# A change to a kernel

A Trainium2 kernel in raw Bass. Each change is traced through the code before it is run; then its result is given, and at the end why.

## The inputs

From the reference program:

~~~python
kernel_name = 'mk_adaln_attn_ffn_d1_seqx_r8_8cbaf1'
~~~

The reference program's inputs, by name, type and shape:

~~~text
x: float32 [128, 32, 256]
itok_B_0_7: int32 [128]
itok_B_1_198: int32 [128]
L0_cond_weights: float32 [8, 32, 32]
L0_attn_wq: float32 [256, 256]
L0_attn_wk: float32 [256, 256]
L0_attn_wv: float32 [256, 256]
L0_attn_wp: float32 [256, 256]
L0_cond2_weights: float32 [200, 32, 32]
L0_ffn_router_w: float32 [256, 16]
L0_ffn_gate_w: float32 [16, 256, 96]
L0_ffn_up_w: float32 [16, 256, 96]
L0_ffn_down_w: float32 [16, 96, 256]
~~~

## The kernel

This version passes the check below. Parts that the changes do not touch are left out, as marked.

~~~python
import concourse.bass as bass
from concourse import mybir
from contextlib import ExitStack
P = 128
BATCH, SEQ, D = 128, 32, 256
TOKENS = BATCH * SEQ
TILES = TOKENS // P
TG = 4
GROUPS = TILES // TG
GT = TG * P
BT = P // SEQ
KC = D // P
H, HD = 16, 16
HC = P // HD
VW = HD + 1
# ... lines 16 to 22 stand in the diff
LATE = EXPERT_TILES - EARLY
DEAD_ROW = E * PITCH
PACK = 6
# ... lines 26 to 38 stand in the diff
QMAX = 127.0
NEG = -1e37
C_MIN = 1e-25
STAGES = 4
Y_ROWS = TOKENS * TOPK
fp32 = mybir.dt.float32
bf16 = mybir.dt.bfloat16
i32 = mybir.dt.int32
# ... lines 47 to 49 left out
AX = mybir.AxisListType
# ... lines 51 to 53 left out
def build_in(ctx, nc, x, sub, cond, w_mix1, wq, wk, wv, wp, w_mix2, w_router, w_gate, w_up, w_down, out):
    def sb(name, shape, dt=fp32):
        return ctx.enter_context(nc.sbuf_tensor(name, shape, dt))
    def sem(name):
# ... lines 58 to 64 stand in the diff
    KX_WORDS = KC * HC * GT
    kx = [arena[:, i * KX_WORDS:(i + 1) * KX_WORDS].rearrange("p (c h t) -> p c h t", c=KC, h=HC) for i in range(2)]
    vx = sb("vx", [P, TG * BT, SLOTS, SLOTS * VW])
    ids = sb("ids", [P, 2], i32)
    bd1 = [sb(f"bd1_{i}", [P, TG, BT, SEQ]) for i in range(2)]
    bd2 = [sb(f"bd2_{i}", [P, TG, BT, SEQ]) for i in range(2)]
    w_nat = X[:, 16:24, :].rearrange("p (w o) d -> p w o d", w=4)
    w_z = X[:, 24:32, :].rearrange("p (w o) d -> p w o d", w=4)
    w_q = X[:, 12:16, :].rearrange("p t d -> p (t d)").bitcast(bf16).rearrange("p (w o d) -> p w o d", w=4, o=KC)
    wT = sb("wT", [P, 4, KC, D], bf16)
# ... lines 75 to 80 left out
    rw = sb("rw", [P, KC, SEQ])
    rt_cols = sb("rt_cols", [P, P])
    ident = sb("ident", [P, P])
# ... lines 84 to 86 left out
    before = sb("before", [P, P], bf16)
# ... lines 88 to 93 left out
    expert_no = sb("expert_no", [P, E])
# ... lines 95 to 107 left out
    xq = sb("xq", [P, KC, GT], bf16)
    oq = sb("oq", [P, KC, GT], bf16)
    s_row = sb("s_row", [P, GT])
    qT = [sb(f"qT{i}", [P, KC, GT]) for i in range(2)]
    kT = sb("kT", [P, KC, GT])
# ... lines 113 to 119 left out
    hrow = sb("hrow", [P, 2, TG, TOPK, ROW])
    hT = sb("hT", [P, KC, GT])
    top = sb("top", [P, TG, 8])
    topi = sb("topi", [P, TG, 8], u32)
    second = sb("second", [P, TG])
    ratio = sb("ratio", [P, TG])
# ... lines 126 to 140 stand in the diff
    xe = [xe_all[:, i, :] for i in range(DEEP)]
    xeT = [qT[0][:, i, 0:D].rearrange("p (c t) -> p c t", c=KC) for i in range(2)]
    sg = [kT[:, 0, i * F:(i + 1) * F] for i in range(2)]
    hh = [kT[:, 1, i * F:(i + 1) * F] for i in range(2)]
# ... lines 145 to 174 stand in the diff
    early_expert = sb("early_expert", [P, EARLY_WORDS], i32)
    late_row = sb("late_row", [P, LATE], i32)
    late_expert = sb("late_expert", [P, LATE_WORDS], i32)
    bank = [ctx.enter_context(nc.psum_tensor(f"bank{i}", [P, 512], fp32)) for i in range(8)]
    ps_a, ps_q, ps_k, ps_pt, ps_o, ps_c = bank[0], bank[1], bank[2], bank[5], bank[6], bank[7]
    ps_s = [bank[3], bank[4]]
    ps_h = [ps_c, ps_a]
    ids_in, w_in, rw_in = sem("ids_in"), sem("w_in"), sem("rw_in")
    mix_got, mix_put, bd1_in, bd2_in = [[sem(f"{n}{i}") for i in range(m)] for n, m in (("mix_got", 2), ("mix_put", 3), ("bd1_in", 2), ("bd2_in", 2))]
    x_in = [sem("x_in0"), sem("x_in1")]
    const_ok, bdz_ok, vxz_ok, zero0_ok, zero1_ok = [sem(n) for n in ("const_ok", "bdz_ok", "vxz_ok", "zero0_ok", "zero1_ok")]
    wabs_ok, am_sum, am_ok, wT_ps, wT_ok = [sem(n) for n in ("wabs_ok", "am_sum", "am_ok", "wT_ps", "wT_ok")]
    causal_ok = sem("causal_ok")
    y_ready, var_ok, rstd_ok, centred, s1_ok, z1_ok = [sem(n) for n in ("y_ready", "var_ok", "rstd_ok", "centred", "s1_ok", "z1_ok")]
    o_var_ok, o_rstd_ok, o_centred, mul_ok, sp_ok, z2_ok = [sem(n) for n in ("o_var_ok", "o_rstd_ok", "o_centred", "mul_ok", "sp_ok", "z2_ok")]
    xqT_ready, xqT_copied, srow_ready, srow_copied = [sem(n) for n in ("xqT_ready", "xqT_copied", "srow_ready", "srow_copied")]
    q_ready, q_copied, k_ready, k_scaled, v_ready, v_copied = [sem(n) for n in ("q_ready", "q_copied", "k_ready", "k_scaled", "v_ready", "v_copied")]
    kx_in, v_put, vx_in = sem("kx_in"), sem("v_put"), sem("vx_in")
    sc_ready, sc_copied, mx_ok, sub_ok, exp_ok = [sem(n) for n in ("sc_ready", "sc_copied", "mx_ok", "sub_ok", "exp_ok")]
    pT_ready, pT_copied, o_ready, o_ok = [sem(n) for n in ("pT_ready", "pT_copied", "o_ready", "o_ok")]
    oqT_ready, oqT_copied, proj_ready, x1_ok, h_ready, h_copied = [sem(n) for n in ("oqT_ready", "oqT_copied", "proj_ready", "x1_ok", "h_ready", "h_copied")]
# ... lines 196 to 210 stand in the diff
        eng.wait_ge(s, (g - lag) * per_group + nth)
    def absent(g):
        return not 0 <= g < GROUPS
# ... lines 214 to 226 left out
    with nc.Block() as block:
        @block.sync
        def _(sp):
            sp.dma_start(ids[:, 0:1], sub.unsqueeze(1)).then_inc(ids_in, 16)
            sp.dma_start(ids[:, 1:2], cond.unsqueeze(1)).then_inc(ids_in, 16)
            for i, w in enumerate((wq, wk, wv, wp)):
                sp.dma_start(w_nat[:, i], w.rearrange("(o p) d -> p o d", p=P)).then_inc(w_in, 16)
            def load_x(g):
                sp.dma_start(X[:, g * TG:(g + 1) * TG, :], x_v[:, g * TG:(g + 1) * TG, :]).then_inc(x_in[g % 2], 16)
# ... lines 236 to 275 left out
            def spread_k(g):
# ... lines 277 to 279 left out
                wait(sp, sc_ready, g, TG, TG, lag=2)
# ... lines 281 to 291 left out
            def spread_v(g):
                if absent(g):
                    return
                if g == 0:
                    sp.wait_ge(vxz_ok, 1)
                wait(sp, v_put, g, 16, 16)
# ... lines 298 to 303 stand in the diff
                load_bd1(it + 2)
# ... lines 305 to 310 stand in the diff
            E_PIECE = E // 2
            pieces = [(half_, c, e) for half_ in range(2) for c in range(KC) for e in range(0, E, E_PIECE)]
            for n, (half_, c, e) in enumerate(pieces):
                if n:
                    sp.wait_ge(gu_in, 16 * n)
                sp.dma_start(gu[:, c, e:e + E_PIECE, half_ * F:(half_ + 1) * F],
                             (w_gate, w_up)[half_][e:e + E_PIECE, c * P:(c + 1) * P, :].rearrange("e p f -> p e f")).then_inc(gu_in, 16)
            sp.wait_ge(sc_ready, TILES)
            for n in range(2):
                if n:
                    sp.wait_ge(dw_in, 16 * n)
                sp.dma_start(dw[:, n * E_PIECE:(n + 1) * E_PIECE, :], w_down[n * E_PIECE:(n + 1) * E_PIECE].rearrange("e f d -> f e d")).then_inc(dw_in, 16)
            def load_rows(k, row):
                since(sp, hh_ok, k, DEEP)
                sp.dma_start(xe[k % DEEP], routed[bass.ds(row, P), :]).then_inc(xe_in[k % DEEP], 16)
            early_regs = [sp.alloc_register(f"early_row{m}") for m in range(EARLY)]
            sp.wait_ge(early_row_ok, 1)
            sp.load(early_regs, early_row[0:1, :])
            early_rows = [sp.snap(r, donate=True, min_val=0, max_val=DEAD_ROW) for r in early_regs]
            for i in range(2):
# ... lines 331 to 338 stand in the diff
            sp.wait_ge(late_row_ok, 1)
            for i in range(LATE // ROWS_AT_ONCE):
                sp.load(late_sets[i], late_row[0:1, i * ROWS_AT_ONCE:(i + 1) * ROWS_AT_ONCE])
                late_rows = [sp.snap(r, donate=True, min_val=0, max_val=DEAD_ROW) for r in late_sets[i]]
# ... lines 343 to 350 stand in the diff
                sp.wait_ge(y_put[j], 16 * ((EXPERT_TILES - j + DEEP - 1) // DEEP))
            for q in range(FIN):
                sp.dma_start(fin[q], y_v[:, q * TF:(q + 1) * TF, :, :]).then_inc(fin_in[q], 16)
            sp.wait_ge(out_put, 16 * (TILES // TF))
        @block.gpsimd
        def _(pool):
            g_ = nc.gpsimd
            for t_, v_ in ((ident, 0.0), (ones, 1.0), (ones_b, 1.0), (before, 1.0), (seen, 1.0), (own, 1.0), (half, -0.5)):
                g_.memset(t_[tuple([slice(None)] * len(t_.shape))], v_)
            pool.drain()
            g_.affine_select(out=ident[:, :], in_=ident[:, :], compare_op=ALU.not_equal, fill=1.0, base=0, pattern=[[-1, P]], channel_multiplier=1)
            g_.affine_select(out=before[:, :], in_=before[:, :], compare_op=ALU.is_gt, fill=0.0, base=0, pattern=[[1, P]], channel_multiplier=-1)
            g_.affine_select(out=seen[:, :, :], in_=seen[:, :, :], compare_op=ALU.is_ge, fill=0.0, base=0, pattern=[[-SEQ, BT], [-1, SEQ]], channel_multiplier=1)
            g_.affine_select(out=own[:, :], in_=own[:, :], compare_op=ALU.is_ge, fill=0.0, base=0, pattern=[[-SEQ, BT]], channel_multiplier=1)
            pool.drain()
            g_.affine_select(out=own[:, :], in_=own[:, :], compare_op=ALU.is_ge, fill=0.0, base=SEQ - 1, pattern=[[SEQ, BT]], channel_multiplier=-1)
            g_.tensor_copy(ident_b[:, :], ident[:, :])
# ... lines 368 to 370 left out
            def get_mix(i):
                table = (w_mix1, w_mix2)[i].rearrange("s c d -> s (c d)")
                g_.indirect_dma_start(mix_rows[i], None, table, bass.IndirectOffsetOnAxis(ap=ids[:, i:i + 1], axis=0)).then_inc(mix_got[i], 16)
# ... lines 374 to 376 left out
                last = g_.memset(bd1[i][:, :, :, :], 0.0)
            last.then_inc(bdz_ok, 1)
            g_.memset(v_sb[:, :, :, :], 1.0)
# ... lines 380 to 407 stand in the diff
            def zero_kx1():
                pool.wait_ge(z1_ok, 1)
                g_.memset(kx[1][:, :, :, :], 0.0).then_inc(zero1_ok, 1)
            def rstd_x(g):
# ... lines 412 to 414 left out
                g_.tensor_scalar(veps[:, 0, :], mv[:, 0, :, 1], EPS, None, ALU.add)
                pool.drain()
                g_.tensor_tensor(rstd[:, 0, :], veps[:, 0, :], half[:, 0, :], ALU.pow).then_inc(rstd_ok, 1)
            def rstd_o(g):
# ... lines 419 to 421 left out
                g_.tensor_scalar(veps[:, 1, :], mv[:, 1, :, 1], EPS, None, ALU.add)
                pool.drain()
                g_.tensor_tensor(rstd[:, 1, :], veps[:, 1, :], half[:, 1, :], ALU.pow).then_inc(o_rstd_ok, 1)
            def sub_max(g, t):
                if absent(g) or g == GROUPS - 1:
                    return
                wait(pool, mx_ok, g, TG, t + 1)
                g_.tensor_tensor(sc[t % 2][:, :, :], sc[t % 2][:, :, :], mx[t % 2][:, :].unsqueeze(2).to_broadcast([P, H, SEQ]),
                                 ALU.subtract).then_inc(sub_ok, 1)
            def number(g):
# ... lines 432 to 435 left out
                slot = hrow[:, g % 2, :, :, D]
                g_.tensor_scalar(slot, slot, 2.0 * TOPK * GT, None, ALU.add).then_inc(slot_ok, 1)
            def scatter(g, t, k):
                if absent(g):
                    return
                if t == 0 and k == 0:
                    wait(pool, pos_ok, g, 1, 1)
                    wait(pool, meta_ok, g, 1, 1)
                    wait(pool, h_copied, g, 2, 2)
# ... lines 445 to 453 stand in the diff
                scatter(it - 4, 0, 1)
                if it == 0:
                    zero_kx1()
                sub_max(it - 1, 0)
                rstd_o(it - 2)
                number(it - 3)
# ... lines 460 to 467 stand in the diff
                scatter(it - 4, 3, 0)
                sub_max(it - 1, 3)
                scatter(it - 4, 3, 1)
            for it in range(GROUPS + STAGES):
                iteration(it)
            def put_rows(k, j, i, _):
# ... lines 474 to 477 left out
                g_.indirect_dma_start(y_d, bass.IndirectOffsetOnAxis(ap=di[:, n:n + 1], axis=0), ye[n], None,
                                      bounds_check=Y_ROWS - 1, oob_is_err=False).then_inc(y_put[n], 16)
# ... lines 480 to 482 left out
        def _(act):
            a_ = nc.scalar
            a_.memzero(kx[0][:, :, :, :]).then_inc(zero0_ok, 1)
            a_.memzero(vx[:, :, :, :]).then_inc(vxz_ok, 1)
            def copy_w():
                act.wait_ge(wT_ps, 1)
                for i in range(2):
                    a_.activation(wT[:, 2 * i:2 * i + 2, :, :], ps_s[i][:, :].bitcast(bf16).rearrange("p (w c o) -> p w c o", w=2, c=KC), ACT.Copy).then_inc(wT_ok, 1)
# ... lines 491 to 513 left out
            def copy_x(g, c):
# ... lines 515 to 519 left out
                a_.activation(xq[:, c, :], (ps_q, ps_k)[c][:, :], ACT.Copy, bias=-MAGIC).then_inc(xqT_copied, 1)
            def copy_o(g, c):
# ... lines 522 to 525 left out
                a_.activation(oq[:, c, :], ps_h[c][:, :], ACT.Copy, bias=-MAGIC).then_inc(oqT_copied, 1)
            def copy_srow(g):
# ... lines 528 to 531 left out
                a_.activation(s_row[:, :], ps_a[:, :], ACT.Copy).then_inc(srow_copied, 1)
            def copy_q(g, cc):
# ... lines 534 to 536 left out
                wait(act, sc_ready, g, TG, TG, lag=2)
                if g < 2:
                    act.wait_ge(mix_put[g + 1], 16)
                a_.activation(qT[g % 2][:, cc, :], ps_q[:, :], ACT.Copy).then_inc(q_copied, 1)
# ... lines 541 to 557 left out
            def copy_scores(g, t):
                if absent(g):
                    return
                wait(act, sc_ready, g, TG, t + 1)
# ... lines 562 to 565 left out
                a_.activation(sc[t % 2][:, :, :].rearrange("p h j -> p (h j)"), ps_s[t % 2][:, :], ACT.Copy).then_inc(sc_copied, 1)
# ... lines 567 to 577 left out
            def copy_pT(g, t):
# ... lines 579 to 585 left out
                a_.activation(pT[t % 2][:, :, :], ps_pt[:, :].rearrange("p (c i) -> p c i", c=SLOTS), ACT.Copy).then_inc(pT_copied, 1)
            def copy_h(g, n):
# ... lines 588 to 592 left out
                for k in range(TOPK):
                    last = a_.activation(hrow[:, g % 2, 2 * n:2 * n + 2, k, 0:D], ps_a[:, :].rearrange("p (t d) -> p t d", t=2), ACT.Copy)
                last.then_inc(h_copied, 1)
            def copy_hT(g, n):
# ... lines 597 to 601 left out
                a_.activation(hT[:, :, 2 * n * P:(2 * n + 2) * P], ps_h[n][:, :].rearrange("p (c t) -> p c t", c=KC), ACT.Copy).then_inc(hT_copied, 1)
            def copy_rtT(g):
                if absent(g):
# ... lines 605 to 613 stand in the diff
                wait(act, second_ok, g, 1, 1)
                a_.activation(ratio[:, :], second[:, :], ACT.Exp).then_inc(ratio_ok, 1)
            def iteration(it):
# ... lines 617 to 645 left out
                copy_pT(it - 1, 1)
                exp_(it - 1, 2)
                copy_q(it, 1)
# ... lines 649 to 656 stand in the diff
            a_.activation(warm[:, :], warm[:, :], ACT.Silu)
            def step(k, j, i, _):
                if not (isinstance(k, int) and k >= EXPERT_TILES):
                    since(act, xeT_ready, k, 0)
                    a_.activation(xeT[j % 2], bank[1 - j % 2][:, 0:D].rearrange("p (c t) -> p c t", c=KC), ACT.Copy).then_inc(xeT_copied, 1)
                if not (isinstance(k, int) and not 1 <= k <= EXPERT_TILES):
                    n = (j + 1) % 2
                    since(act, gu_ready, k, 1)
                    since(act, hh_ok, k, 3)
                    a_.activation(sg[n], bank[2 + n][:, 0:F], ACT.Silu).then_inc(silu_ok, 1)
                if not (isinstance(k, int) and k < 3):
# ... lines 668 to 670 left out
                    a_.activation(ye[n], bank[6 + n % 2][:, 0:D], ACT.Copy).then_inc(ye_copied, 1)
            for k in range(EXPERT_TILES + LAG):
                step(k, k % DEEP, k // DEEP, None)
            for q in range(FIN):
                act.wait_ge(fin_ok, q + 1)
                act.dma_start(out_v[:, q * TF:(q + 1) * TF, :], X[:, q * TF:(q + 1) * TF, :]).then_inc(out_put, 16)
        @block.vector
        def _(dve):
            v = nc.vector
            dve.wait_ge(w_in, 64)
            v.tensor_reduce(wabs[:, :], w_nat[:, :, :, :], AX.XY, ALU.add, apply_absolute_value=True).then_inc(wabs_ok, 1)
# ... lines 682 to 722 left out
            def step_x(g):
# ... lines 724 to 731 left out
                v.scalar_tensor_tensor(out=s_v[:, :], in0=amax[:, 0, :], scalar=am_neg[:, 2:3], in1=rstd[:, 0, :], op0=ALU.mult, op1=ALU.mult).then_inc(s1_ok, 1)
# ... lines 733 to 756 left out
            def scale_k(g, cc):
# ... lines 758 to 762 left out
                v.tensor_tensor(kT[:, cc, :], ps_k[:, :], s_row[:, :], ALU.mult).then_inc(k_scaled, 1)
            def row_max(g, t):
# ... lines 765 to 771 left out
                v.tensor_reduce(mx[t % 2][:, :], sc[t % 2][:, :, :], AX.X, ALU.max).then_inc(mx_ok, 1)
                if g == GROUPS - 1:
                    dve.drain()
                    v.tensor_tensor(sc[t % 2][:, :, :], sc[t % 2][:, :, :], mx[t % 2][:, :].unsqueeze(2).to_broadcast([P, H, SEQ]),
                                    ALU.subtract).then_inc(sub_ok, 1)
            def norm_o(g, t):
# ... lines 778 to 785 left out
                v.tensor_tensor(o_sb[:, t, :].rearrange("p (h r) -> p h r", r=HD), o[:, :, 0:HD], rs[:, :].unsqueeze(2).to_broadcast([P, H, HD]),
                                ALU.mult).then_inc(o_ok, 1)
# ... lines 788 to 804 left out
            def rivals(g):
# ... lines 806 to 811 left out
                v.tensor_tensor(second[:, :], top[:, :, 1], top[:, :, 0], ALU.subtract).then_inc(second_ok, 1)
            def route(g):
# ... lines 814 to 822 left out
                v.tensor_tensor(both[:, :, :], hot[:, :, 0, :], hot[:, :, 1, :], ALU.add).then_inc(both_ok, 1)
            def choose(g):
# ... lines 825 to 834 left out
                v.tensor_tensor(meta[:, :, 1, 1], ratio[:, :], meta[:, :, 0, 1], ALU.mult).then_inc(meta_ok, 1)
            def place(g):
# ... lines 837 to 839 left out
                v.tensor_tensor(pos[:, :, :], ps_a[:, 0:TG * E].rearrange("p (t e) -> p t e", e=E),
                                filled[:, :].unsqueeze(1).to_broadcast([P, TG, E]), ALU.add)
                dve.drain()
                v.tensor_tensor(filled[:, :], filled[:, :], ps_a[:, TG * E:(TG + 1) * E], ALU.add).then_inc(rank_used, 1)
                v.tensor_tensor(posh[:, :, :, :], hot[:, :, :, :], pos[:, :, :].unsqueeze(2).to_broadcast([P, TG, TOPK, E]), ALU.mult)
                dve.drain()
                with nc.allow_low_precision(reason="one whole number below 2**24 and zeros"):
                    v.tensor_reduce(posi[g % 2][:, :, :], posh[:, :, :, :], AX.X, ALU.add).then_inc(pos_ok, 1)
            def see():
                dve.wait_ge(const_ok, 1)
                v.tensor_tensor(seen[:, :, :], seen[:, :, :], own[:, :].unsqueeze(2).to_broadcast([P, BT, SEQ]), ALU.mult)
                dve.drain()
                v.tensor_reduce(causal[:, :], seen[:, :, :].rearrange("p b j -> p j b"), AX.X, ALU.add)
                dve.drain()
                v.tensor_scalar(causal_b[:, :], causal[:, :], 1.0, -NEG, ALU.subtract, ALU.mult).then_inc(causal_ok, 1)
            def early_count():
                dve.drain()
                v.scalar_tensor_tensor(out=full[:, :], in0=expert_no[:, :], scalar=-float(PITCH), in1=filled[:, :], op0=ALU.mult, op1=ALU.add)
            def running(first):
                for n, step_ in enumerate((1, 2, 4, 8)):
                    dve.drain()
                    v.tensor_tensor(cum[(n + 1) % 2][:, E // 2:], cum[n % 2][:, E // 2:], cum[n % 2][:, E // 2 - step_:E // 2 + E - step_], ALU.add)
                    if n == 0:
# ... lines 863 to 903 stand in the diff
                stats1(it, 1)
                norm_o(it - 2, 2)
                moments_x(it)
                if it == 0:
                    see()
                stats_o(it - 2, 2)
# ... lines 910 to 915 stand in the diff
                row_max(it - 1, 0)
                rivals(it - 3)
# ... lines 918 to 931 left out
                if it == GROUPS + 1:
                    early_table()
                residual(it - 2, 0)
                norm_o(it - 1, 1)
            for it in range(GROUPS + STAGES):
# ... lines 937 to 968 stand in the diff
                    since(dve, silu_ok, k, 1)
                    v.scalar_tensor_tensor(out=hh[n % 2], in0=sg[n % 2], scalar=xe[n][:, D + 1:D + 2], in1=bank[2 + n % 2][:, F:2 * F], op0=ALU.mult, op1=ALU.mult)
                    put_before(dve, j, i, 1)
                    v.tensor_copy(di[:, n:n + 1], xe[n][:, D:D + 1]).then_inc(hh_ok, 1)
                if not (isinstance(k, int) and not 2 <= k <= EXPERT_TILES + 1):
                    n = j % 2
                    since(dve, hhT_ready, k, 2)
                    since(dve, ye_ready, k, 4)
                    if k == TABLE_STEP:
                        v.tensor_copy(late_row[0:1, :], bank[4 + n][0:1, P:P + LATE]).then_inc(late_row_ok, 1)
                        v.tensor_copy(late_expert[0:1, :], bank[4 + n][0:1, 2 * P:2 * P + LATE_WORDS]).then_inc(late_expert_ok, 1)
                    v.tensor_copy(hhT[n], bank[4 + n][0:F, 0:P]).then_inc(hhT_copied, 1)
            for k in range(EXPERT_TILES + LAG):
                step(k, k % DEEP, k // DEEP, None)
                late_table(k)
            for q in range(FIN):
                dve.wait_ge(fin_in[q], 16)
                xq_ = X[:, q * TF:(q + 1) * TF, :]
                v.tensor_tensor(xq_, xq_, fin[q][:, :, 0, :], ALU.add)
                dve.drain()
                v.tensor_tensor(xq_, xq_, fin[q][:, :, 1, :], ALU.add).then_inc(fin_ok, 1)
        @block.tensor
        def _(pe):
            t_ = nc.tensor
            def keep_busy(n):
                for _ in range(n):
                    t_.matmul(ps_pt[:, :], ones_b[:, :], ones_b[:, :].unsqueeze(1).to_broadcast([P, TG, P]), start=True, stop=True)
# ... lines 996 to 998 left out
            t_.matmul(bank[0][:, 0:4], ones[:, :], wabs[:, :], start=True, stop=True).then_inc(am_sum, 1)
            keep_busy(12)
            def transpose_w():
                pe.wait_ge(am_ok, 1)
                for i in range(4):
                    ps = ps_s[i // 2][:, :].bitcast(bf16).rearrange("p (w c o) -> p w c o", w=2, c=KC)
# ... lines 1005 to 1084 left out
            def scores(g, t):
# ... lines 1086 to 1102 left out
                last.then_inc(sc_ready, 1)
# ... lines 1104 to 1163 left out
            def router(g):
# ... lines 1165 to 1169 left out
                for c in range(KC):
                    for t in range(TG):
                        last = t_.matmul(ps_c[t * SEQ:(t + 1) * SEQ, 0:P], rw[:, c, :], hT[:, c, t * P:(t + 1) * P], start=(c == 0), stop=(c == KC - 1))
                last.then_inc(rtT_ready, 1)
            def transpose_r(g):
# ... lines 1175 to 1177 left out
                t_.transpose(ps_c[:, P:2 * P], rt_cols[:, :], ident[:, :]).then_inc(rt_ready, 1)
            def rank(g):
# ... lines 1180 to 1186 left out
                for k in range(1, TG):
                    t_.matmul(ps_a[:, k * E:TG * E], ones_b[:, :], m[:, 0:(TG - k) * E], start=(k == 1), stop=False, skip_group_check=True)
                t_.matmul(ps_a[:, 0:TG * E], before[:, :], m, start=False, stop=True, skip_group_check=True)
# ... lines 1190 to 1195 stand in the diff
                mix1(it, 1)
                if it == 0:
                    transpose_w()
# ... lines 1199 to 1224 left out
                transpose_o(it - 2, 1)
                transpose_p(it - 1, 1)
                project_q(it, 1)
# ... lines 1228 to 1233 stand in the diff
                iteration(it)
            pe.wait_ge(gu_in, 16 * 8)
            pe.wait_ge(dw_in, 16 * 2)
            early_regs = [pe.alloc_register(f"early_experts{m}") for m in range(EARLY_WORDS)]
            late_regs = [pe.alloc_register(f"late_experts{m}") for m in range(LATE_WORDS)]
            pe.wait_ge(early_expert_ok, 1)
            pe.load(early_regs, early_expert[0:1, :])
            words = [[pe.snap(r, min_val=0, max_val=E ** PACK - 1) for r in early_regs], None]
            def late_words():
                pe.wait_ge(late_expert_ok, 1)
                pe.load(late_regs, late_expert[0:1, :])
                words[1] = [pe.snap(r, min_val=0, max_val=E ** PACK - 1) for r in late_regs]
            def expert(k):
                part, m = (0, k) if k < EARLY else (1, k - EARLY)
                return (words[part][m // PACK] // E ** (m % PACK)) % E
            def step(k):
                j, i = k % DEEP, k // DEEP
                if k < EXPERT_TILES:
                    pe.wait_ge(xe_in[j], 16 * i + 16)
                    if k == 1:
                        pe.wait_ge(rank_used, GROUPS)
                    for c in range(KC):
                        last = t_.transpose(bank[1 - j % 2][:, c * P:(c + 1) * P], xe[j][:, c * P:(c + 1) * P], ident[:, :])
                    last.then_inc(xeT_ready, 1)
                if not (isinstance(k, int) and not 1 <= k <= EXPERT_TILES):
                    n = (j + 1) % 2
                    since(pe, xeT_copied, k, 1)
                    for c in range(KC):
                        last = t_.matmul(bank[2 + n][:, 0:2 * F], xeT[n][:, c, :], gu[:, c, bass.ds(expert(k - 1), 1), :].rearrange("p o f -> p (o f)"), start=(c == 0), stop=(c == KC - 1))
                    last.then_inc(gu_ready, 1)
                if not (isinstance(k, int) and not 2 <= k <= EXPERT_TILES + 1):
                    n = j % 2
                    since(pe, hh_ok, k, 2)
                    if k == TABLE_STEP:
                        pe.wait_ge(late_table_ok, 1)
                        t_.transpose(bank[4 + n][:, P:2 * P], row_of[:, 0:1].to_broadcast([P, P]), ident[:, :])
                        t_.matmul(bank[4 + n][:, 2 * P:2 * P + LATE_WORDS], which[:, 0:1].to_broadcast([P, P]), packing[:, :], start=True, stop=True)
                    t_.transpose(bank[4 + n][0:F, 0:P], hh[n], ident[:, :]).then_inc(hhT_ready, 1)
                if not (isinstance(k, int) and k < 3):
                    n = (j + 1) % 2
                    since(pe, hhT_copied, k, 3)
                    since(pe, ye_copied, k, 5)
                    t_.matmul(bank[6 + n][:, 0:D], hhT[n], dw[:, bass.ds(expert(k - LAG), 1), :].rearrange("p o d -> p (o d)"), start=True, stop=True).then_inc(ye_ready, 1)
# ... lines 1277 to 1282 left out
def kernel(**inputs):
# ... lines 1284 to 1288 left out
    for name in _INS:
        a = _np.ascontiguousarray(inputs[name])
        arrays[f"in_{name}"] = a
        args.append(nc.dram_tensor(f"in_{name}", a.shape, mybir.dt.from_np(a.dtype), kind="ExternalInput").ap())
    args.append(nc.dram_tensor("out_x", (BATCH, SEQ, D), fp32, kind="ExternalOutput").ap())
# ... lines 1294 to 1296 left out
~~~

## The check

Each version is built for the chip and then run in the instruction-level simulator with its race detector on. The run must end, and the outputs must be finite and agree with the reference within bounds. A version can fail by a data race, a semaphore race, a deadlock, NaN or inf, wrong values, a read of memory that it has not written, or a refusal by the build. The simulator fills memory that was never written with NaN and refuses most reads of bytes that still belong to an earlier tile.

## Change 1, to the kernel above

~~~diff
--- before.py
+++ after.py
@@ -16,7 +16,8 @@
 SLOTS = 4
 E, F, TOPK = 16, 96, 2
 ROW = D + 2
-PITCH = TOKENS + P
+LEAD = P
+PITCH = LEAD + TOKENS
 EXPERT_TILES = (TOKENS * TOPK + E * (P - 1)) // P
 EARLY_GROUPS = 5
 EARLY = -(-(EARLY_GROUPS * GT * TOPK - E * (P - 1)) // P)
@@ -26,13 +27,13 @@
 EARLY_WORDS = -(-EARLY // PACK)
 LATE_WORDS = -(-LATE // PACK)
 ROWS_AT_ONCE = 9
+LEADS = 3
 TABLE_STEP = 8
 LATE_WORDS_STEP = EARLY - 2
 LAG = 3
 DEEP = 8
 TF = 2
 FIN = TILES // TF
-PADS = 16
 EPS = 1e-5
 AMAX_MIN = 1e-5 * EPS ** 0.5
 MAGIC = 1.5 * 2.0 ** 23
@@ -58,7 +59,7 @@
         return ctx.enter_context(nc.semaphore(name))
     mix_d = [nc.dram_tensor(f"mix{i}_d", [BATCH, SEQ * SEQ], fp32, kind="Internal").ap() for i in range(2)]
     v_d = nc.dram_tensor("v_d", [GT, H * VW], fp32, kind="Internal").ap()
-    routed = nc.dram_tensor("routed", [E * PITCH + P, ROW], fp32, kind="Internal").ap()
+    routed = nc.dram_tensor("routed", [DEAD_ROW + P, ROW], fp32, kind="Internal").ap()
     y_d = nc.dram_tensor("y_d", [Y_ROWS, D], fp32, kind="Internal").ap()
     X = sb("X", [P, TILES, D])
     arena = sb("arena", [P, 2 * KC * HC * GT])
@@ -126,15 +127,14 @@
     hot = sb("hot", [P, TG, TOPK, E])
     both = sb("both", [P, TG, E], bf16)
     den = sb("den", [P, TG])
-    filled = sb("filled", [P, E])
+    filled_all = sb("filled", [P, E + 1])
+    filled = filled_all[:, 0:E]
     pos = sb("pos", [P, TG, E])
     posh = sb("posh", [P, TG, TOPK, E])
     posi = [sb(f"posi{i}", [P, TG, TOPK], i32) for i in range(2)]
-    GU_WORDS, DW_WORDS, PAD_WORDS = KC * E * 2 * F, E * D, PADS * ROW
+    GU_WORDS, DW_WORDS = KC * E * 2 * F, E * D
     gu = arena[:, 0:GU_WORDS].rearrange("p (c e f) -> p c e f", c=KC, e=E)
     dw = arena[0:F, GU_WORDS:GU_WORDS + DW_WORDS].rearrange("p (e d) -> p e d", e=E)
-    PAD_AT = GU_WORDS + DW_WORDS
-    pad = arena[:, PAD_AT:PAD_AT + PAD_WORDS].rearrange("p (k r) -> p k r", r=ROW)
     FIN_WORDS = TF * TOPK * D
     fin = [arena[:, i * FIN_WORDS:(i + 1) * FIN_WORDS].rearrange("p (t k d) -> p t k d", t=TF, k=TOPK) for i in range(FIN)]
     xe_all = sb("xe", [P, DEEP, ROW])
@@ -145,30 +145,23 @@
     hhT = [sc[i][:, :, :].rearrange("p h j -> p (h j)")[0:F, 0:P] for i in range(2)]
     ye = [cen[:, i // TG, i % TG, :] for i in range(DEEP)]
     di = sb("di", [P, DEEP], i32)
-    eighth = sb("eighth", [P, E])
-    pad_at = sb("pad_at", [P, 3])
-    pad_no = sb("pad_no", [P, PADS])
-    pad_i = sb("pad_i", [P, 1], i32)
-    sel = sb("sel", [P, E])
     cnt = sb("cnt", [P, E])
     cum = [sb(f"cum{i}", [P, E // 2 + E]) for i in range(2)]
-    tile_no = sb("tile_no", [P, EARLY])
-    tile_of = sb("tile_of", [P, 1])
-    past = sb("past", [P, EARLY, E])
-    skip = sb("skip", [P, EARLY, E])
-    ek_all = sb("ek_all", [P, EARLY_WORDS, PACK])
-    ek = ek_all[:, :, :].rearrange("p w i -> p (w i)")[:, 0:EARLY]
-    place_of = sb("place_of", [P, PACK])
+    tile_no = sb("tile_no", [P, 1])
+    tile_row = sb("tile_row", [P, 1])
+    blank = sb("blank", [P, ROW])
     full = sb("full", [P, E])
     taken = sb("taken", [P, E + 1])
     early_of = sb("early_of", [P, E + 1])
-    jump = sb("jump", [P, E])
-    late_no = sb("late_no", [P, E])
+    jump = [sb(f"jump{i}", [P, E]) for i in range(2)]
     late_jump = sb("late_jump", [P, E])
-    late_past = sb("late_past", [P, E])
-    late_skip = sb("late_skip", [P, E])
+    reach = sb("reach", [P, E])
+    past = sb("past", [P, E])
+    skip = sb("skip", [P, E])
+    stop = sb("stop", [P, E])
     base_row = sb("base_row", [P, 1])
     row_of = sb("row_of", [P, 1])
+    last_row = sb("last_row", [P, 1])
     which = sb("which", [P, 1])
     packing = sb("packing", [P, LATE_WORDS])
     early_row = sb("early_row", [P, EARLY], i32)
@@ -196,15 +189,14 @@
     hT_ready, hT_copied, rtT_ready, rtT_copied, rt_ready, second_ok, rt_read, ratio_ok, both_ok, meta_ok, slot_ok, rank_ready, rank_used, pos_ok = [
         sem(n) for n in ("hT_ready", "hT_copied", "rtT_ready", "rtT_copied", "rt_ready", "second_ok", "rt_read", "ratio_ok", "both_ok", "meta_ok", "slot_ok", "rank_ready", "rank_used", "pos_ok")]
     scattered = [sem(f"scattered{i}") for i in range(2)]
-    gu_in, dw_in, pad_ok, padi_ok, padded, early_row_ok, early_expert_ok, late_table_ok, late_row_ok, late_expert_ok = [
-        sem(n) for n in ("gu_in", "dw_in", "pad_ok", "padi_ok", "padded", "early_row_ok", "early_expert_ok", "late_table_ok", "late_row_ok", "late_expert_ok")]
+    gu_in, dw_in, blank_ok, led_in, early_table_ok, early_table_out, early_row_ok, early_expert_ok, late_table_ok, late_row_ok, late_expert_ok = [
+        sem(n) for n in ("gu_in", "dw_in", "blank_ok", "led_in", "early_table_ok", "early_table_out", "early_row_ok", "early_expert_ok", "late_table_ok", "late_row_ok", "late_expert_ok")]
     xe_in = [sem(f"xe_in{i}") for i in range(DEEP)]
     y_put = [sem(f"y_put{i}") for i in range(DEEP)]
     xeT_ready, xeT_copied, gu_ready, silu_ok, hh_ok, hhT_ready, hhT_copied, ye_ready, ye_copied = [
         sem(n) for n in ("xeT_ready", "xeT_copied", "gu_ready", "silu_ok", "hh_ok", "hhT_ready", "hhT_copied", "ye_ready", "ye_copied")]
     fin_in = [sem(f"fin_in{i}") for i in range(FIN)]
     fin_ok, out_put = sem("fin_ok"), sem("out_put")
-    pad_slot_ok, dead_put = sem("pad_slot_ok"), sem("dead_put")
     def wait(eng, s, g, per_group, nth, lag=0):
         if isinstance(g, int) and g < lag:
             return
@@ -298,6 +290,11 @@
                 wait(sp, o_ready, g, TG, TG, lag=1)
                 for s in range(SLOTS):
                     sp.dma_start(vx[s * SEQ:(s + 1) * SEQ, :, s, :], v_slots[s]).then_inc(vx_in, 16)
+            def lead_in(n):
+                if n == 0:
+                    sp.wait_ge(blank_ok, 1)
+                for e in range(n * LEADS, min((n + 1) * LEADS, E + 1)):
+                    sp.dma_start(routed[e * PITCH:e * PITCH + LEAD, :], blank[:, :]).then_inc(led_in, 16)
             def iteration(it):
                 put_v(it - 1)
                 spread_v(it - 1)
@@ -305,6 +302,8 @@
                 load_bd2(it - 1)
                 next_x(it + 2)
                 spread_k(it)
+                if 1 <= it < GROUPS:
+                    lead_in(it - 1)
             for it in range(GROUPS + STAGES):
                 iteration(it)
             sp.wait_ge(sc_ready, TILES - TG)
@@ -331,8 +330,6 @@
                 sp.wait_ge(scattered[i], 16 * TG * TOPK * ((EARLY_GROUPS + 1 - i) // 2))
             for k in range(DEEP):
                 load_rows(k, early_rows[k])
-            sp.wait_ge(pad_slot_ok, 1)
-            sp.dma_start(routed[DEAD_ROW:DEAD_ROW + P, :].rearrange("(p k) r -> p (k r)", k=PADS), pad[0:P // PADS, :, :].rearrange("p k r -> p (k r)")).then_inc(dead_put, 16)
             for k in range(DEEP, EARLY):
                 load_rows(k, early_rows[k])
             late_sets = [[sp.alloc_register(f"late_row{i}_{m}") for m in range(ROWS_AT_ONCE)] for i in range(LATE // ROWS_AT_ONCE)]
@@ -343,8 +340,7 @@
                 if i == 0:
                     for i_ in range(2):
                         sp.wait_ge(scattered[i_], 16 * TOPK * TILES // 2)
-                    sp.wait_ge(padded, 16)
-                    sp.wait_ge(dead_put, 16)
+                    sp.wait_ge(led_in, 16 * (E + 1))
                 for m in range(ROWS_AT_ONCE):
                     load_rows(EARLY + i * ROWS_AT_ONCE + m, late_rows[m])
             for j in range(DEEP):
@@ -380,28 +376,21 @@
             for i in range(2):
                 last = g_.memset(bd2[i][:, :, :, :], 0.0)
             last.then_inc(bdz_ok, 1)
-            g_.iota(pad_no[:, :], [[1, PADS]], base=Y_ROWS, channel_multiplier=0, allow_small_or_imprecise_dtypes=True)
-            g_.iota(pad_at[:, 0:1], [[0, 1]], base=0, channel_multiplier=PADS, allow_small_or_imprecise_dtypes=True)
-            g_.iota(tile_no[:, :], [[1, EARLY]], base=0, channel_multiplier=0, allow_small_or_imprecise_dtypes=True)
-            g_.iota(tile_of[:, :], [[0, 1]], base=0, channel_multiplier=1, allow_small_or_imprecise_dtypes=True)
+            g_.iota(tile_no[:, :], [[0, 1]], base=0, channel_multiplier=1, allow_small_or_imprecise_dtypes=True)
+            g_.iota(tile_row[:, :], [[0, 1]], base=LEAD, channel_multiplier=P, allow_small_or_imprecise_dtypes=True)
             g_.memset(taken[:, :], 0.0)
             g_.memset(early_of[:, :], 0.0)
             g_.memset(packing[:, :], 0.0)
             g_.memset(cum[0][:, :], 0.0)
             g_.memset(cum[1][:, :], 0.0)
-            g_.memset(eighth[:, :], 1.0)
-            g_.memset(ek_all[:, :, :], 0.0)
-            for i in range(PACK):
-                g_.memset(place_of[:, i:i + 1], float(E ** i))
+            g_.memset(blank[:, :], 0.0)
             g_.iota(expert_no[:, :], [[1, E]], base=0, channel_multiplier=0, allow_small_or_imprecise_dtypes=True)
-            g_.iota(filled[:, :], [[PITCH, E]], base=0, channel_multiplier=0, allow_small_or_imprecise_dtypes=True)
+            g_.iota(filled_all[:, :], [[PITCH, E + 1]], base=LEAD, channel_multiplier=0, allow_small_or_imprecise_dtypes=True)
             for i in range(2):
                 g_.iota(hrow[:, i, :, :, D], [[TOPK * P, TG], [1, TOPK]], base=(i - 2) * TOPK * GT, channel_multiplier=TOPK, allow_small_or_imprecise_dtypes=True)
             get_mix(1)
             pool.drain()
-            g_.affine_select(out=eighth[:, :], in_=eighth[:, :], compare_op=ALU.is_ge, fill=0.0, base=0, pattern=[[-(P // E), E]], channel_multiplier=1)
-            pool.drain()
-            g_.affine_select(out=eighth[:, :], in_=eighth[:, :], compare_op=ALU.is_ge, fill=0.0, base=P // E - 1, pattern=[[P // E, E]], channel_multiplier=-1)
+            g_.memset(blank[:, D:D + 1], float(Y_ROWS)).then_inc(blank_ok, 1)
             for i in range(PACK):
                 g_.affine_select(out=packing[:, :], in_=packing[:, :], compare_op=ALU.not_equal, fill=float(E ** i), base=-i, pattern=[[-PACK, LATE_WORDS]], channel_multiplier=1)
                 pool.drain()
@@ -445,9 +434,6 @@
                     wait(pool, slot_ok, g, 1, 1)
                 g_.indirect_dma_start(routed, bass.IndirectOffsetOnAxis(ap=posi[g % 2][:, t, k:k + 1], axis=0),
                                       hrow[:, g % 2, t, k, :], None).then_inc(scattered[g % 2], 16)
-            def put_pad():
-                pool.wait_ge(padi_ok, 1)
-                g_.indirect_dma_start(routed, bass.IndirectOffsetOnAxis(ap=pad_i[:, 0:1], axis=0), pad.rearrange("p k r -> p (k r)"), None).then_inc(padded, 16)
             def iteration(it):
                 scatter(it - 4, 0, 0)
                 rstd_x(it)
@@ -460,8 +446,6 @@
                 scatter(it - 4, 1, 0)
                 sub_max(it - 1, 1)
                 scatter(it - 4, 1, 1)
-                if it == GROUPS + STAGES - 1:
-                    put_pad()
                 scatter(it - 4, 2, 0)
                 sub_max(it - 1, 2)
                 scatter(it - 4, 2, 1)
@@ -605,9 +589,6 @@
                     return
                 wait(act, rtT_ready, g, 1, 1)
                 a_.activation(rt_cols[:, :], ps_c[:, 0:P], ACT.Copy).then_inc(rtT_copied, 1)
-            def zero_pad():
-                act.wait_ge(sc_ready, TILES)
-                a_.memzero(pad[:, :, :]).then_inc(pad_ok, 1)
             def exp_router(g):
                 if absent(g):
                     return
@@ -649,8 +630,6 @@
                 copy_v(it, 1)
                 if it == 0:
                     spread_k0()
-                if it == GROUPS + 1:
-                    zero_pad()
             for it in range(GROUPS + STAGES):
                 iteration(it)
             act.wait_ge(const_ok, 1)
@@ -863,41 +842,39 @@
                         first()
                 dve.drain()
                 return cum[0][:, E // 2:]
+            def early_ends():
+                dve.drain()
+                v.tensor_scalar(full[:, :], full[:, :], 1.0 / P, (LEAD - 0.25) / P + 0.5, ALU.mult, ALU.subtract)
+                dve.drain()
+                v.tensor_scalar(full[:, :], full[:, :], MAGIC, None, ALU.add)
+                dve.drain()
+                v.tensor_scalar(cum[0][:, E // 2:], full[:, :], MAGIC, None, ALU.subtract)
+                running(lambda: v.tensor_scalar(jump[0][:, :], cum[0][:, E // 2:], -float(P), float(PITCH), ALU.mult, ALU.add))
             def early_table():
-                dve.drain()
-                v.tensor_scalar(full[:, :], full[:, :], 1.0 / P, 0.5 - 0.25 / P, ALU.mult, ALU.subtract)
-                v.tensor_tensor(sel[:, :], eighth[:, :], expert_no[:, :], ALU.mult)
-                dve.drain()
-                v.tensor_scalar(full[:, :], full[:, :], MAGIC, None, ALU.add)
-                v.tensor_reduce(pad_at[:, 2:3], sel[:, :], AX.X, ALU.add)
-                dve.drain()
-                v.tensor_scalar(full[:, :], full[:, :], MAGIC, None, ALU.subtract)
-                v.scalar_tensor_tensor(out=pad_at[:, 0:1], in0=pad_at[:, 2:3], scalar=-float(P), in1=pad_at[:, 0:1], op0=ALU.mult, op1=ALU.add)
-                dve.drain()
-                v.tensor_copy(cum[0][:, E // 2:], full[:, :])
-                ends = running(lambda: v.tensor_scalar(jump[:, :], full[:, :], -float(P), float(PITCH), ALU.mult, ALU.add))
-                v.tensor_tensor(past[:, :, :], tile_no[:, :].unsqueeze(2).to_broadcast([P, EARLY, E]), ends.unsqueeze(1).to_broadcast([P, EARLY, E]), ALU.is_ge)
+                ends = cum[0][:, E // 2:]
+                dve.drain()
+                v.tensor_scalar(past[:, :], ends, tile_no[:, 0:1], None, ALU.is_le)
                 v.tensor_scalar(taken[:, 1:E + 1], ends, float(EARLY), None, ALU.min)
                 dve.drain()
-                v.tensor_tensor(skip[:, :, :], past[:, :, :], jump[:, :].unsqueeze(1).to_broadcast([P, EARLY, E]), ALU.mult)
+                v.tensor_tensor(skip[:, :], past[:, :], jump[0][:, :], ALU.mult)
+                v.tensor_reduce(which[:, :], past[:, :], AX.X, ALU.add)
+                dve.drain()
+                v.tensor_reduce(row_of[:, :], skip[:, :], AX.X, ALU.add)
                 v.tensor_tensor(early_of[:, 0:E], taken[:, 1:E + 1], taken[:, 0:E], ALU.subtract)
                 dve.drain()
-                v.tensor_reduce(ek, skip[:, :, :], AX.X, ALU.add)
-                v.tensor_tensor(jump[:, :], early_of[:, 1:E + 1], early_of[:, 0:E], ALU.subtract)
-                dve.drain()
-                v.scalar_tensor_tensor(out=early_row[:, :], in0=tile_no[:, :], scalar=float(P), in1=ek, op0=ALU.mult, op1=ALU.add).then_inc(early_row_ok, 1)
-                v.tensor_scalar(jump[:, :], jump[:, :], float(P), float(PITCH), ALU.mult, ALU.add)
-                v.tensor_tensor(base_row[:, :], tile_of[:, :], early_of[:, 0:1], ALU.add)
-                dve.drain()
-                v.tensor_reduce(ek, past[:, :, :], AX.X, ALU.add)
-                v.tensor_scalar(base_row[:, :], base_row[:, :], float(P), None, ALU.mult)
-                dve.drain()
-                v.tensor_tensor(ek_all[:, :, :], ek_all[:, :, :], place_of[:, :].unsqueeze(1).to_broadcast([P, EARLY_WORDS, PACK]), ALU.mult)
-                dve.drain()
-                with nc.allow_low_precision(reason="sums of whole numbers below 2**24"):
-                    v.tensor_reduce(early_expert[:, :], ek_all[:, :, :], AX.X, ALU.add).then_inc(early_expert_ok, 1)
+                v.tensor_tensor(row_of[:, :], row_of[:, :], tile_row[:, :], ALU.add).then_inc(early_table_ok, 1)
+                v.tensor_tensor(jump[1][:, :], early_of[:, 1:E + 1], early_of[:, 0:E], ALU.subtract)
+                v.scalar_tensor_tensor(out=base_row[:, :], in0=early_of[:, 0:1], scalar=float(P), in1=tile_row[:, :], op0=ALU.mult, op1=ALU.add)
+                dve.drain()
+                v.tensor_scalar(jump[1][:, :], jump[1][:, :], float(P), float(PITCH), ALU.mult, ALU.add)
+            def early_rows():
+                dve.wait_ge(early_table_out, 1)
+                v.tensor_copy(early_row[0:1, :], ps_q[0:1, 0:EARLY]).then_inc(early_row_ok, 1)
+                v.tensor_copy(early_expert[0:1, :], ps_q[0:1, P:P + EARLY_WORDS]).then_inc(early_expert_ok, 1)
             def iteration(it):
                 residual(it - 3, 1)
+                if it == GROUPS + 2:
+                    early_rows()
                 stats_o(it - 2, 0)
                 stats_o(it - 2, 1)
                 stats1(it, 0)
@@ -910,6 +887,8 @@
                 norm_o(it - 2, 3)
                 stats_o(it - 2, 3)
                 moments_o(it - 2)
+                if it == GROUPS + 1:
+                    early_ends()
                 largest_x(it)
                 step_x(it)
                 round_x(it)
@@ -937,32 +916,32 @@
                 iteration(it)
             dve.drain()
             v.scalar_tensor_tensor(out=cnt[:, :], in0=expert_no[:, :], scalar=-float(PITCH), in1=filled[:, :], op0=ALU.mult, op1=ALU.add)
-            v.tensor_tensor(sel[:, :], eighth[:, :], filled[:, :], ALU.mult)
+            v.tensor_tensor(reach[:, :], filled_all[:, 1:E + 1], filled[:, :], ALU.subtract)
             dve.drain()
-            v.tensor_scalar(cnt[:, :], cnt[:, :], float(P - 1), 1.0 / P, ALU.add, ALU.mult)
-            v.tensor_reduce(pad_at[:, 1:2], sel[:, :], AX.X, ALU.add)
+            v.tensor_scalar(cnt[:, :], cnt[:, :], float(P - 1 - LEAD), 1.0 / P, ALU.add, ALU.mult)
             dve.drain()
             v.tensor_scalar(cnt[:, :], cnt[:, :], 0.5 - 0.25 / P, MAGIC, ALU.subtract, ALU.add)
-            v.tensor_tensor(pad_at[:, 1:2], pad_at[:, 1:2], pad_at[:, 0:1], ALU.add)
             dve.drain()
             v.scalar_tensor_tensor(out=cum[0][:, E // 2:], in0=cnt[:, :], scalar=MAGIC, in1=early_of[:, 0:E], op0=ALU.subtract, op1=ALU.subtract)
-            dve.wait_ge(pad_ok, 1)
-            v.tensor_scalar(pad[:, :, D], pad_no[:, :], 0.0, None, ALU.add).then_inc(pad_slot_ok, 1)
-            v.tensor_copy(pad_i[:, :], pad_at[:, 1:2]).then_inc(padi_ok, 1)
-            late_ends = running(lambda: v.scalar_tensor_tensor(out=late_jump[:, :], in0=cum[0][:, E // 2:], scalar=-float(P), in1=jump[:, :], op0=ALU.mult, op1=ALU.add))
+            late_ends = running(lambda: v.scalar_tensor_tensor(out=late_jump[:, :], in0=cum[0][:, E // 2:], scalar=-float(P), in1=jump[1][:, :], op0=ALU.mult, op1=ALU.add))
             def late_table(s):
                 if s == 1:
-                    v.tensor_scalar(late_past[:, :], late_ends, tile_of[:, 0:1], None, ALU.is_le)
+                    v.tensor_scalar(past[:, :], late_ends, tile_no[:, 0:1], None, ALU.is_le)
                 if s == 2:
                     dve.drain()
-                    v.tensor_tensor(late_skip[:, :], late_past[:, :], late_jump[:, :], ALU.mult)
-                    v.tensor_reduce(which[:, :], late_past[:, 0:E - 1], AX.X, ALU.add)
+                    v.tensor_tensor(skip[:, :], past[:, :], late_jump[:, :], ALU.mult)
+                    v.tensor_tensor(stop[:, :], past[:, :], reach[:, :], ALU.mult)
+                    v.tensor_reduce(which[:, :], past[:, 0:E - 1], AX.X, ALU.add)
                 if s == 3:
                     dve.drain()
-                    v.tensor_reduce(row_of[:, :], late_skip[:, :], AX.X, ALU.add)
+                    v.tensor_reduce(row_of[:, :], skip[:, :], AX.X, ALU.add)
+                    v.tensor_reduce(last_row[:, :], stop[:, :], AX.X, ALU.add)
                 if s == 4:
                     dve.drain()
-                    v.tensor_scalar(row_of[:, :], row_of[:, :], base_row[:, 0:1], float(DEAD_ROW), ALU.add, ALU.min).then_inc(late_table_ok, 1)
+                    v.tensor_scalar(last_row[:, :], last_row[:, :], filled[:, 0:1], -float(P), ALU.add, ALU.add)
+                if s == 5:
+                    dve.drain()
+                    v.tensor_scalar(row_of[:, :], row_of[:, :], base_row[:, 0:1], last_row[:, 0:1], ALU.add, ALU.min).then_inc(late_table_ok, 1)
             def step(k, j, i, _):
                 if not (isinstance(k, int) and not 1 <= k <= EXPERT_TILES):
                     n = (j - 1) % DEEP
@@ -1190,6 +1169,10 @@
                 for k in range(TG):
                     last = t_.matmul(ps_a[:, TG * E:(TG + 1) * E], ones_b[:, :], m[:, k * E:(k + 1) * E], start=(k == 0), stop=(k == TG - 1), skip_group_check=True)
                 last.then_inc(rank_ready, 1)
+            def early_table():
+                pe.wait_ge(early_table_ok, 1)
+                t_.transpose(ps_q[:, 0:P], row_of[:, 0:1].to_broadcast([P, P]), ident[:, :])
+                t_.matmul(ps_q[:, P:P + EARLY_WORDS], which[:, 0:1].to_broadcast([P, P]), packing[:, 0:EARLY_WORDS], start=True, stop=True).then_inc(early_table_out, 1)
             def iteration(it):
                 mix1(it, 0)
                 mix2_T(it - 3, 0)
@@ -1228,6 +1211,8 @@
                 project_v(it, 1)
                 project_o(it - 2, 0)
                 project_o(it - 2, 1)
+                if it == GROUPS + 1:
+                    early_table()
                 attend(it - 1, 1)
                 transpose_p(it - 1, 2)
             for it in range(GROUPS + STAGES):
~~~

### Trace

1. The diff, hunk by hunk.
 - `LEAD = P`, with `PITCH` still 4224; `LEADS = 3`; `PADS` is removed.
 - `routed` gets `DEAD_ROW + P` rows. `filled_all` is `[P, 17]` and `filled` is its first 16 columns. `pad` leaves the arena.
 - The SBUF tables change: `tile_no` is `[P,1]`; `tile_row`, `blank`, `jump[0..1]`, `reach`, `stop` and `last_row` appear.
 - Semaphores `blank_ok`, `led_in`, `early_table_ok` and `early_table_out` replace five pad semaphores.
 - SP gains `lead_in` and loses the dead-row DMA; its late wait is now on `led_in`.
 - Pool gets new iotas and `blank`; `put_pad` goes. ScalarE loses `zero_pad`.
 - DVE has `early_ends`, a new `early_table`, `early_rows`, and a late table clamped by `last_row`. PE has `early_table` in `ps_q`.

2. Constants: TOKENS 4096, GROUPS 8, EXPERT_TILES 79, EARLY ceil(3088/128) = 25, LATE 54, EARLY_WORDS 5, LATE_WORDS 9, DEAD_ROW 67584. `routed` has 67712 rows. The last lead, e = 16, covers 67584..67711, so it fits.

3. Lead writes. `blank` is memset to 0, `pool.drain()` follows, and the column D memset carries `blank_ok`. SP waits for it at n = 0. Trips it = 1..7 give n = 0..6: leads 0-2, 3-5, up to 15-16 at n = 5, none at n = 6. That is 17 DMAs, 272 increments, against `16 * (E + 1)` = 272. Only the total is waited for, so no partial count is trusted. Scattered rows begin at e*4224+128, beyond the lead; expert e holds at most 4096 rows and ends at (e+1)*4224. The regions are disjoint.

4. Early counts. `full` is 128 + count. The scale and subtraction give count/128 + 0.25/128 - 0.5. Count 0 rounds to 0, 127 gives 0.494 to 0, 128 gives 0.502 to 1. This is the floor. `running` drains first, writes `cum[1]`, `cum[0]`, `cum[1]`, `cum[0]`, and `jump[0]` reads `cum[0]` at n = 0 before the next drain and overwrite. The call of `early_count` is left out, so its place is not judged.

5. Early rows. For tile m of expert e, the sum of (4224 - 128 t) over earlier experts plus 128 + 128m gives e*4224 + 128 + 128(m - start). The reads are of full tiles only, so no unwritten row is touched. `which` is complete before the drains preceding `early_table_ok`, and the final `row_of` write carries that increment.

6. Could the fifth early word overflow? `packing[:, 0:5]` covers tiles 24..29, while the old table had zeros after 24. If fewer than 30 full early tiles exist, `which[29]` is 16 and 16*16**5 = 2**24, above the snap maximum. The remainders of 16 experts sum to about 8 tiles of 40, leaving about 32. Values then stay below 2**24. This depends on data and is a small risk.

7. PE table. `transpose` and `matmul` write columns 0..127 and 128..132 of `ps_q`, inside one bank and disjoint. By the Trainium skill's PSUM page, a first-flag matmul clears bits and not data, so the transposed values stay. `packing` is written by Pool with drains before its later increments, and reaches PE through DVE. Group 7 is the last user of `ps_q` for q, at it = 7. Whether `project_o` or `mix2_T` uses this bank lies in omitted lines and is not guessed.

8. Deadlock? PE at it = 9 waits for DVE's `early_table`, after both `project_o` calls. DVE reads the result at the start of it = 10. The printed DVE work before its table refers to PE work issued before the new wait; attention for group 8 is absent. No printed cycle appears.

9. Reuse of `past`, `skip`, `which` and `row_of`. Late writes happen in steps 1..5, after DVE has met `early_table_out`, which rides on PE's last instruction. PE's reads are complete.

10. Late counts: `cnt` + (127 - 128) gives (count+127)/128, minus 0.498. Count 0 gives 0.494 to 0, 1 gives 0.502 to 1, 128 gives 1.494 to 1. This is the ceiling. `jump[1]` is drained. For expert e, the `reach` sum plus `filled[0]` telescopes to `filled[e]`, so `last_row` is `filled[e] - 128`. `filled_all` column 16 is never incremented: all past gives 67712 - 128 = 67584, the dead rows. The unclamped dead row is at least 67712, so the minimum selects 67584.

11. A partial tile now begins 128 rows before the fill end. With count 40, it takes 88 lead rows and 40 tokens. Lead slot 8192 exceeds `Y_ROWS - 1` and is dropped. With count 300, the third tile starts at relative row 172 instead of 256 and repeats rows 172..255 of its predecessor.

12. Are the repeated `y_d` writes ordered? Tile k+1 uses another `y_put`, and the printed lines show no wait between neighbours. The skill's DMA page says that a queue does not order completion. The bytes are however the same: same row, same expert, same arithmetic, and each indirect DMA names a row once. The final read waits for every `y_put`. Values are right in either order. A detector following runtime rows could call this write overlap a race; the old code also ran direct loads of `routed` beside indirect scatters, which rules out a whole-tensor test but does not decide this case.

13. The late handshake: `late_table(5)` increments `late_table_ok`; PE needs it at step 8, so DVE has no dependence on that PE step. Late SP loads wait for all scatters and all leads. Dropped waits on `padded` and `dead_put` had only removed writes to cover.

14. Weighing: the tables, fills, clamps and handshakes agree. The riskiest access is the duplicate-row write to `y_d`; identical bytes and the final `y_put` waits settle the value, while detection of the overlap stays the main doubt. The word overflow is data dependent and unlikely. A pass is the more likely forecast.

Verdict before the run: it passes the check (chance of passing: 64 in 100).

### Result

The version failed with a data race.

~~~text
RaceCondition: Single-core race (core 0)
WRITE(y_d) without proper synchronization with prior op WRITE(y_d) that updates y_put1 to 64, but this WRITE only waited on y_put1 >= 48. Both are SDMA packets (numbered per (queue, engine) ring, over the whole run, in the order their producers registered them): prior is packet #91 on SWDGE queue 0 (qPoolDynamic) engine 13; current is packet #92 on SWDGE queue 0 (qPoolDynamic) engine 0: different SDMA engines of one queue, and nothing but a waited semaphore orders packets across engines. Remedy: wait the earlier DMA's semaphore before issuing the later one, or keep every packet of one destinat [cut]
Prior Instruction I-1386 :  PL DMACopy out=[dt.float32@y_d_set:[[256, 8192], [1, 256]]] in=[dt.float32@cen_set+256:[[2048, 128], [1, 256]], dt.int32@di_set+1:[[8, 128], [1, 1]], R[Pool_val_8191_1384]] queue=qPoolDynamic mode=Copy oob_is_err=False cce_op=AluOpType.bypass single_packet=False ant_dge_precooked=False  update:S[y_put1]+=16
Current Instruction I-1390 :  PL DMACopy out=[dt.float32@y_d_set:[[256, 8192], [1, 256]]] in=[dt.float32@cen_set+512:[[2048, 128], [1, 256]], dt.int32@di_set+2:[[8, 128], [1, 1]], R[Pool_val_8191_1388]] queue=qPoolDynamic mode=Copy oob_is_err=False cce_op=AluOpType.bypass single_packet=False ant_dge_precooked=False  update:S[y_put2]+=16
~~~

## Trying a fix

Step 12 found it: prior I-1386 (packet #91, engine 13) takes `y_put1` to 64; current I-1390 (packet #92, engine 0) waited only for 48. The message is cut. Pool must await each earlier put; waiting there keeps the `last_row` clamp and orders early-to-late overlaps too.

~~~diff
--- before.py
+++ after.py
@@ -455,4 +455,5 @@
             for it in range(GROUPS + STAGES):
                 iteration(it)
+            put_order = []
             def put_rows(k, j, i, _):
                 if isinstance(k, int) and k < 3:
@@ -460,4 +461,7 @@
                 since(pool, ye_copied, k, 3)
                 n = (j - 3) % DEEP
+                if put_order:
+                    pool.wait_ge(y_put[put_order[-1]], 16 * put_order.count(put_order[-1]))
+                put_order.append(n)
                 g_.indirect_dma_start(y_d, bass.IndirectOffsetOnAxis(ap=di[:, n:n + 1], axis=0), ye[n], None,
                                       bounds_check=Y_ROWS - 1, oob_is_err=False).then_inc(y_put[n], 16)
~~~

Each put now starts after the full count of the one before, so every pair of `y_d` writes is ordered, whatever rows they share. The count is 16 per earlier use of that slot, so tile 26 waits for 64 on `y_put1`. Each wait covers a DMA already issued, so no cycle arises. The next increment of that slot follows the wait. The risks are that the left-out loop does not unroll in Python, and a value fault in the late tables that the race hid. Chance of passing: 86 in 100.

The patched version passed the check.

The pass confirms that ordering the puts removes the reported race and fits the assumption that the left-out loop unrolls; no chip ran the patched version. The fault is cured, with more order than needed. "Pool must await each earlier put" is too strong: full early tiles share no row, and only a clamped late tile repeats any. Given up is the overlap between neighbouring puts.

## Why change 1 failed

The deciding rule, on the Trainium skill's DMA page, is that a shared queue does not order a DMA's write after an earlier DMA's write; a wait on the earlier DMA's completion semaphore does. The old kernel stepped tiles by 128 rows and padded past the fill, so no live slot was written twice.

By the code, both writes carry one row through one expert. Either order should leave the same bytes on a chip, so the patch should change no output there; neither version was run on one.

The trace in hindsight. Step 12 went wrong. Step 11 had the overlap with correct numbers, and step 12 found no wait between neighbours. It then argued from the values, "Values are right in either order", although the check fails any data race whatever the values are. It named the race as possible but left open whether the detector follows runtime rows. Step 14 kept that as the main doubt and still forecast a pass, which was the wrong weighing: a double write with no printed wait between its DMAs had already been found.

The printed code showed the overlap. Four lines of `put_rows`, where a wait could have stood, were left out; the message shows that no sufficient wait stood there. `put_rows` increments `y_put[n]` per slot, neighbouring tiles use different slots, and the clamp repeats rows whenever an expert's count is above 128 and not a multiple of 128.

The arithmetic in steps 10 and 11, on which the overlap rests, holds on recount. The word overflow of step 6 is a data-dependent doubt: the patched version keeps `packing[:, 0:EARLY_WORDS]` and passed on these inputs.

To carry over. When a change shifts a partial tile backwards so that it repeats rows of its neighbour, check where those rows are scattered. Two DMAs that write the same DRAM rows, the second not ordered after the first's completion (as by a semaphore wait), fail this race check even when their bytes are equal.
